# A change to a kernel

A Trainium2 kernel in raw Bass. Each change is traced through the code before it is run; then its result is given, and at the end why.

## The inputs

The reference program's inputs, by name, type and shape:

~~~text
L0_attn_a_u: float32 [16, 256, 128]
L0_attn_a_A_log: float32 [64]
L0_attn_a_D: float32 [128]
L0_attn_a_C_re: float32 [128, 64]
L0_attn_a_C_im: float32 [128, 64]
L0_attn_a_log_dt: float32 [128]
L0_attn_b_W_attn: float32 [768, 128]
L0_attn_b_W_proj: float32 [128, 512]
L0_ffn_Wg: float32 [128, 8]
L0_ffn_bg: float32 [8]
L0_ffn_W1: float32 [8, 128, 256]
L0_ffn_b1: float32 [8, 256]
L0_ffn_W2: float32 [8, 256, 128]
L0_ffn_b2: float32 [8, 128]
~~~

## The kernel

This version passes the check below. Parts that the changes do not touch are left out, as marked.

~~~python
import math
from contextlib import ExitStack
from dataclasses import dataclass
import numpy as np
import concourse.bass as bass
from concourse import mybir
F32 = mybir.dt.float32
F16 = mybir.dt.float16
U32 = mybir.dt.uint32
I32 = mybir.dt.int32
ALU = mybir.AluOpType
ACT = mybir.ActivationFunctionType
AX_X = mybir.AxisListType.X
P = 128
BATCH, SEQ, D = 16, 256, 128
HALVES = SEQ // P
TILES = BATCH * HALVES
STATES = 64
EXPERTS, HIDDEN = 8, 256
HBLK = HIDDEN // P
HEADS, SETS = 16, 4
HD = D // HEADS
EPS = 1e-5
FREQ = 2 * SEQ
BANK = 512
# ... lines 26 to 33 left out
FFN_CHUNKS = TILES // FFN_TILES
CH = FFN_TILES * P
QUADS, LANES = 4, 4
SLOT = 32
SCALE = 1.0 / math.sqrt(HD)
TILE = 3 * BANK
EARLY, LATE, ACROSS = range(3)
BLK = P // 2
STEPS_Q = (((EARLY, 0, 0), (EARLY, 1, BANK), (LATE, 2, 2 * BANK)),
           ((EARLY, 2, 0), (EARLY, 3, BANK), (LATE, 1, 2 * BANK)),
           ((ACROSS, 0, 0), (ACROSS, 1, BANK), (LATE, 3, 2 * BANK)),
           ((ACROSS, 2, 0), (ACROSS, 3, BANK), (LATE, 0, 2 * BANK)))
COLS = 2 * BANK + SETS * BLK
# ... lines 47 to 49 left out
STEPS_B = 4 * QUADS
SUMS_B = KINDS * QUADS
MASKS_Q = 3
PROBS = 8
# ... lines 54 to 67 left out
def dft_constants():
# ... lines 69 to 84 left out
    def by_sample(m):
        return np.ascontiguousarray(m.T.reshape(HALVES, P, m.shape[0]).transpose(1, 0, 2)).astype(np.float32)
# ... lines 87 to 104 left out
def build_in(nc, dr, out, ctx):
    def sb(name, shape, dt=F32, of=ctx):
        return of.enter_context(nc.sbuf_tensor(name, shape, dt))
    def sem(name):
        return ctx.enter_context(nc.semaphore(name))
    psum = ctx.enter_context(nc.psum_tensor("psum", [P, 8 * BANK], F32))
    def bank(n):
        return psum[:, n * BANK:(n + 1) * BANK]
    stream = sb("stream", [P, TILES, D])
    mixed = sb("mixed", [P, TILES, D])
# ... lines 115 to 124 left out
    rstd, offset = sb("rstd", [P, TILES]), sb("offset", [P, TILES])
# ... lines 126 to 139 left out
    wproj = sb("wproj", [P, SETS, D])
# ... lines 141 to 148 left out
    with ExitStack() as own:
# ... lines 150 to 154 left out
        folded = sb("folded", [P, 2, 2, BANK], of=own)
# ... lines 156 to 165 left out
        prod = sb("prod", [P, 2, 4, BANK], of=own)
        yhat = sb("yhat", [P, 2, 4, BANK], of=own)
    with ExitStack() as own:
        at_x = sb("at_x", [P, 2, 2, SEQ], F16, of=own)
        parts = sb("parts", [P, 2, 2, SETS + 2, SEQ], F16, of=own)
        qstack = sb("qstack", [P, 2, QUADS, SETS, SEQ], F16, of=own)
        kstack = sb("kstack", [P, 2, QUADS, SEQ], F16, of=own)
# ... lines 173 to 177 left out
        prob = sb("prob", [P, PROBS, TILE], of=own)
        o_tok = sb("o_tok", [P, 2, BANK], of=own)
        o_norm = sb("o_norm", [P, HALVES, 2 * 2 * LANES, SLOT], of=own)
        rden = sb("rden", [P, 2 * BOUNDED, QUADS, 2 * 2 * LANES, 2], of=own)
        o_rows = sb("o_rows", [P, HALVES, SETS, P], of=own)
# ... lines 183 to 205 left out
    scratch = nc.dram_tensor("qk_parts", [2, ROWS, QUADS, SETS + 2, SEQ], F16, kind="Internal").ap()
# ... lines 207 to 214 left out
    s_cols, s_small, s_forward, s_taps, s_inverse, s_w1, s_w2, s_expw, s_attw = (sem(n) for n in (
        "landed_tap_cols", "landed_small", "landed_forward", "landed_taps", "landed_inverse", "landed_w1", "landed_w2",
        "landed_expert_rows", "landed_attn_weights"))
    s_x = [sem(f"landed_x{i}") for i in range(CONV_CHUNKS)]
    s_kept, s_stored = sem("kept_x_stored"), sem("out_stored")
    SMALL, EXPW, ATTW = 2 * 16, 6 * 16, 2 * 16
    @dataclass
    class Norm:
# ... lines 223 to 225 left out
        rstd: object
        out: object
    def new_norm(tag):
        return Norm(*(sem(f"{tag}_{n}") for n in ("bn_stats", "bn_aggr", "var_eps", "rstd", "normed")))
    conv_norm, expert_norm, mixed_norm = new_norm("conv"), new_norm("expert"), new_norm("mixed")
    half_ready = sem("minus_half_set")
    dt_ready, z_ready, leaped, weight_zeroed, weight_ready, gridded, gridded_too, powered, tapped = (sem(n) for n in (
        "neg_a_dt", "z_ready", "leaped", "weight_zeroed", "weight_ready", "gridded", "gridded_by_gpsimd", "powered",
        "tapped"))
    ktap_copied, khat_up, khat_copied = sem("ktap_copied"), sem("khat_up"), sem("khat_copied")
    ktap_moved, skip_added = sem("ktap_moved"), sem("skip_added")
    rows_first, rows_second, taps_turned = sem("first_tap_rows"), sem("second_tap_rows"), sem("taps_turned")
    scaled, high_cut, w1_low, w2_low, qkv_low = (sem(n) for n in (
        "weights_scaled", "high_cut", "w1_low_cut", "w2_low_cut", "qkv_low_cut"))
    wg_high, wg_cut, logits_begun = sem("wg_high_cut"), sem("wg_cut"), sem("logits_begun")
    b2_scaled, b2_high, b2_cut = sem("b2_scaled"), sem("b2_high_cut"), sem("b2_cut")
    transformed, multiplied, combined, inverted, conv_out = (sem(n) for n in (
        "transformed", "multiplied", "combined", "inverted", "conv_out"))
    conv_negated, offset_ready, mean_negated, route_offset, conv_normed, fold_first, summed_up, differed = (sem(n) for n in (
        "conv_mean_negated", "offset_ready", "mean_negated", "route_offset", "conv_normed_by_scalar", "first_folded", "fold_sums", "fold_differences"))
    xt_up, xt_copied, xt_high, xt_low, logit_up, routed, gap_exp = (sem(n) for n in (
        "xt_up", "xt_copied", "xt_high", "xt_low", "logits_up", "routed", "gap_exp"))
    combt_up, combt_copied, base_up, based = (sem(n) for n in ("comb_t_up", "comb_t_copied", "base_up", "based"))
    last_down, last_accum = sem("last_expert_down"), sem("last_expert_accumulated")
    hid_up, relued, low_first, low_second, down_up, accum = (sem(n) for n in (
        "hidden_up", "relued", "low_first_half", "low_second_half", "down_up", "accumulated"))
    STEPS = 13
    STACK = 2 * 2 * LANES * 16
    ranged, range_up, counted, count_up, judged = (sem(n) for n in (
        "weight_ranged", "weight_range_up", "counted", "count_up", "judged"))
    zeroed, at_up, at_high, at_low, qkv_up, hi_done, lo_done, v_up, v_copied = (sem(n) for n in (
# ... lines 257 to 264 stand in the diff
    g_pe, g_act, g_dve, g_dma = (sem(n) for n in ("gen_tensor", "gen_scalar", "gen_vector", "gen_dma"))
    l_in, l_p, l_v, l_t, l_a, l_out = (sem(n) for n in (
        "loop_loads", "loop_tensor", "loop_vector", "loop_inverse", "loop_scalar", "loop_stores"))
    IN, PEN, VN, AN, OUTN = 16 * (2 + HALVES), 3, 5, 2, 16 * SETS
    @dataclass
    class Experts:
# ... lines 271 to 278 left out
    first = Experts(0, False, stream, mixed, hidden_first, hidden_parts_first, w1, w2)
    second = Experts(FFN_CHUNKS, False, stream, mixed, hidden_second, hidden_parts_second, w1, w2)
    gen_first = Experts(2 * FFN_CHUNKS, True, stream, mixed, hidden_whole, None, gen_w1, gen_w2)
    gen_second = Experts(3 * FFN_CHUNKS, True, stream, mixed, hidden_whole, None, gen_w1, gen_w2)
# ... lines 283 to 291 left out
    def vector_norm_eps(e, norm, i, t0, n):
        e.wait_ge(norm.agg, i + 1)
        e.tensor_scalar(vareps[:, t0:t0 + n], meanvar[:, t0:t0 + n, 1], EPS, None, ALU.add).then_inc(norm.eps, 1)
    def gpsimd_norm_rstd(e, norm, i, t0, n):
        e.wait_ge(norm.eps, i + 1)
        e.tensor_tensor(rstd[:, t0:t0 + n], vareps[:, t0:t0 + n], minus_half[:, t0:t0 + n], ALU.pow)\
         .then_inc(norm.rstd, 1)
    def vector_norm_tiles(e, norm, i, x, t0, n):
        e.wait_ge(norm.rstd, i + 1)
        for t in range(t0, t0 + n):
            last = e.tensor_scalar(normed[:, t, :], x[:, t, :], meanvar[:, t, 0:1], rstd[:, t:t + 1],
# ... lines 303 to 306 left out
    def vector_conv_stats(e, ch):
        tiles = range(ch * CONV_TILES, (ch + 1) * CONV_TILES)
        e.wait_ge(s_x[ch], 16)
        for t in tiles:
            last = e.bn_stats(stats[:, t, :], stream[:, t, :])
# ... lines 312 to 319 left out
    def gpsimd_conv_offset(e, ch):
        tiles = slice(ch * CONV_TILES, (ch + 1) * CONV_TILES)
        e.tensor_scalar(offset[:, tiles], meanvar[:, tiles, 0], -1.0, None, ALU.mult).then_inc(conv_negated, 1)
        e.wait_ge(conv_norm.rstd, ch + 1)
        e.wait_ge(conv_negated, ch + 1)
        e.tensor_tensor(offset[:, tiles], offset[:, tiles], rstd[:, tiles], ALU.mult).then_inc(offset_ready, 1)
    def scalar_conv_normed(e, ch):
        e.wait_ge(offset_ready, ch + 1)
        for t in range(ch * CONV_TILES, (ch + 1) * CONV_TILES):
            last = e.activation(normed[:, t, :], stream[:, t, :], ACT.Identity, scale=rstd[:, t:t + 1],
# ... lines 330 to 338 left out
    def vector_fold_first(e):
        wait_to_fold(e, 0)
        fold(e, 0, 0, ALU.add).then_inc(fold_first, 1)
        fold(e, 0, 1, ALU.subtract).then_inc(fold_first, 1)
    def gpsimd_fold(e, ch):
        wait_to_fold(e, ch)
        fold(e, ch, 0, ALU.add).then_inc(summed_up, 1)
# ... lines 346 to 348 left out
    def sync_loads(e):
        def load_x(i):
            tiles = slice(i * CONV_TILES, (i + 1) * CONV_TILES)
            e.dma_start(stream[:, tiles, :], x_tiles[:, tiles, :]).then_inc(s_x[i], 16)
# ... lines 353 to 372 left out
        e.dma_start(wproj[:], dr["w_proj_rows"]).then_inc(s_attw, 16)
    def sync_keep(e):
        for ch in range(CONV_CHUNKS):
            tiles = slice(ch * CONV_TILES, (ch + 1) * CONV_TILES)
            e.wait_ge(conv_out, HALVES * (ch + 1))
            e.dma_start(kept_x[:, tiles], stream[:, tiles]).then_inc(s_kept, 16)
# ... lines 379 to 402 left out
    def ktap_move(s, r):
        turned = psum[QUARTER * s:QUARTER * (s + 1), 4 * BANK:6 * BANK]
# ... lines 405 to 414 left out
    def vector_taps(e):
# ... lines 416 to 421 left out
        for j in range(2):
            rows = slice(j * STATES, (j + 1) * STATES)
            last = e.tensor_tensor(weight[rows, :, 0, :, j, :], leap[rows].rearrange("p q (g s) -> p g s q", s=2),
                                   tap_cols[rows, 0:2 * GROUPS].rearrange("p (g s a) -> p g s a", s=2, a=1).to_broadcast(
# ... lines 426 to 439 left out
        e.tensor_tensor(ktap[0:1, 0, :], ktap[0:1, 0, :], skip_d[:], ALU.add).then_inc(skip_added, 1)
        vector_conv_stats(e, 1)
        vector_fold_first(e)
    def tensor_taps(e):
        e.wait_ge(weight_ready, 1)
        for g in range(GROUPS):
# ... lines 446 to 449 left out
            last = e.matmul(psum[SLOT * lane:SLOT * (lane + 1), 6 * BANK + at:6 * BANK + at + 2 * QUARTER],
# ... lines 451 to 455 left out
        for half, landed in enumerate((rows_first, rows_second)):
            e.wait_ge(landed, 1)
            for n in range(LANES * half, LANES * (half + 1)):
                last = e.transpose(psum[:, 4 * BANK + n * P:4 * BANK + (n + 1) * P], tap_rows[:, n, :], eye[:])
# ... lines 460 to 471 left out
    qkv_flat = mixed[:, TILES - (SETS + 2):TILES, :].rearrange("p t m -> p (t m)")
# ... lines 473 to 498 left out
    def gpsimd_cut_biases(e):
        low = slice(COMB, 2 * COMB)
# ... lines 501 to 506 left out
    def gpsimd_low_weights(e, i, n):
        flat, (high, low) = CUTS[i]
        share = flat.shape[1] // CONV_CHUNKS
        cols = slice(n * share, (n + 1) * share)
# ... lines 511 to 538 left out
    def gpsimd_combine(e, ch, f):
# ... lines 540 to 545 left out
        e.tensor_tensor(yhat[:, s, 2 + f, :], prod[:, f, 2, :], prod[:, f, 3, :], ALU.add).then_inc(combined, 1)
# ... lines 547 to 562 left out
    def vector_residual(e, ch):
        halves = stream[:, ch * CONV_TILES:(ch + 1) * CONV_TILES, :].rearrange("p (b h) m -> p h b m", h=HALVES)
        added = [bank(4 + h).rearrange("p (b m) -> p b m", m=D) for h in range(HALVES)]
        if ch in APART:
            e.wait_ge(inverted, HALVES * ch + 1)
            e.tensor_tensor(halves, bank(4).rearrange("p (a b m) -> p a b m", a=1, m=D).to_broadcast(
                [P, HALVES, CONV_BATCHES, D]), halves, ALU.add).then_inc(conv_out, 1)
            e.wait_ge(inverted, HALVES * ch + 2)
            e.wait_ge(conv_out, HALVES * ch + 1)
            e.tensor_tensor(halves[:, 0], halves[:, 0], added[1], ALU.add)
            e.tensor_tensor(halves[:, 1], halves[:, 1], added[1], ALU.subtract).then_inc(conv_out, 1)
        else:
            for h in range(HALVES):
                e.wait_ge(inverted, HALVES * ch + h + 1)
                e.tensor_tensor(halves[:, h], added[h], halves[:, h], ALU.add).then_inc(conv_out, 1)
    def bias_bank(m, ch):
        return bank(6) if m is second and ch == 0 else bank(7)
    def vector_route_stats(e, m, ch):
        if m is second:
            e.wait_ge(attn_done, FFN_TILES * (ch + 1))
        vector_norm_stats(e, expert_norm, m.at + ch, m.x, ch * FFN_TILES, FFN_TILES)
    def gpsimd_route_rstd(e, m, ch):
        gpsimd_norm_rstd(e, expert_norm, m.at + ch, ch * FFN_TILES, FFN_TILES)
    def vector_route_normed(e, m, ch):
        if m is second:
            e.wait_ge(at_up, FFN_TILES // HALVES * (ch + 1))
        vector_norm_out(e, expert_norm, m.at + ch, m.x, ch * FFN_TILES, FFN_TILES)
    def gpsimd_route_offset(e, ch):
        tiles = slice(ch * FFN_TILES, (ch + 1) * FFN_TILES)
        e.tensor_scalar(offset[:, tiles], meanvar[:, tiles, 0], -1.0, None, ALU.mult).then_inc(mean_negated, 1)
        e.wait_ge(expert_norm.rstd, ch + 1)
        e.wait_ge(mean_negated, ch + 1)
        e.tensor_tensor(offset[:, tiles], offset[:, tiles], rstd[:, tiles], ALU.mult).then_inc(route_offset, 1)
    def scalar_route_normed_half(e, ch, half):
        e.wait_ge(route_offset, ch + 1)
        for t in range(2 * half, 2 * (half + 1)):
            t += ch * FFN_TILES
            last = e.activation(normed[:, t, :], stream[:, t, :], ACT.Identity, scale=rstd[:, t:t + 1],
                                bias=offset[:, t:t + 1])
        if half:
            last.then_inc(expert_norm.out, 1)
# ... lines 604 to 606 left out
    def vector_second_normed_half(e, ch, half):
        t0 = ch * FFN_TILES
        if half == 0:
            e.wait_ge(at_up, FFN_TILES // HALVES * (ch + 1))
            vector_norm_tiles(e, expert_norm, second.at + ch, second.x, t0, FFN_TILES // 2)
        else:
            vector_norm_out(e, expert_norm, second.at + ch, second.x, t0 + FFN_TILES // 2, FFN_TILES // 2)
    def tensor_xt(e, m, ch):
        n = m.at + ch
        e.wait_ge(expert_norm.out, n + 1)
# ... lines 617 to 633 left out
    def vector_xt_beside(e):
        n = second.at
# ... lines 636 to 643 left out
    def tensor_logits(e, m, ch):
# ... lines 645 to 653 left out
        for i in range(FFN_TILES):
            tile = slice(i * P, (i + 1) * P)
# ... lines 656 to 663 left out
    def vector_top(e, m, ch):
# ... lines 665 to 667 left out
        if logits_whole(m, ch):
            e.tensor_tensor(logits[:, s], bias_bank(m, ch)[:, 0:FFN_TILES * EXPERTS].rearrange("p (t e) -> p t e", e=EXPERTS),
                            bias, ALU.add).then_inc(routed, 1)
        else:
            made = bias_bank(m, ch)[:, 0:2 * FFN_TILES * EXPERTS].rearrange("p (t k e) -> p t k e", k=2, e=EXPERTS)
            e.scalar_tensor_tensor(out=logits[:, s], in0=made[:, :, 0], scalar=1.0 / WG_SCALE, in1=bias, op0=ALU.mult,
                                   op1=ALU.add).then_inc(logits_begun, 1)
            e.wait_ge(logits_begun, n - 1 if m is first else n - (2 if ch == 0 else 3) + 1)
            e.scalar_tensor_tensor(out=logits[:, s], in0=made[:, :, 1], scalar=1.0 / WG_SCALE, in1=logits[:, s],
                                   op0=ALU.mult, op1=ALU.add).then_inc(routed, 1)
# ... lines 678 to 690 left out
    def vector_pick(e, m, ch):
        n, s = m.at + ch, ch % 2
        at = STEPS * n
        e.wait_ge(routed, at + 3)
        e.wait_ge(gap_exp, n + 1)
        e.tensor_scalar(wpair[:, s, 1, :], gap[:, s, :], 1.0, None, ALU.add).then_inc(routed, 1)
# ... lines 697 to 704 left out
    def vector_comb(e, m, ch):
        n, s = m.at + ch, ch % 2
        at = STEPS * n
# ... lines 708 to 716 left out
        e.tensor_tensor(comb[:, s], pick[:, s, 0], pick[:, s, 1], ALU.add).then_inc(routed, 1)
# ... lines 718 to 759 left out
    def vector_base(e, m, ch):
# ... lines 761 to 763 left out
        e.scalar_tensor_tensor(out=m.y[:, t0:t0 + FFN_TILES, :], in0=bias_bank(m, ch).rearrange("p (t m) -> p t m", m=D),
                               scalar=1.0 if m.whole else 1.0 / B2_SCALE, in1=m.x[:, t0:t0 + FFN_TILES, :],
                               op0=ALU.mult, op1=ALU.add).then_inc(based, 1)
    def tensor_up(e, m, ch, ex):
# ... lines 768 to 773 left out
        for k in range(HBLK):
# ... lines 775 to 777 left out
            cols = slice(k * P, (k + 1) * P)
# ... lines 779 to 805 left out
    def gpsimd_low(e, m, ch, ex):
# ... lines 807 to 809 left out
        e.tensor_tensor(m.hidden_parts[:, r, 1, 1, :], m.hidden[:, r, 1, :], m.hidden_parts[:, r, 0, 1, :],
                        ALU.subtract).then_inc(low_second, 1)
# ... lines 812 to 814 left out
    def is_last(m, ch, ex):
        return m is second and (ch, ex) == (FFN_CHUNKS - 1, EXPERTS - 1)
# ... lines 817 to 820 left out
    def tensor_down(e, m, ch, ex):
# ... lines 822 to 826 left out
        else:
            e.wait_ge(low_first, i + 1)
            e.wait_ge(low_second, i + 1)
# ... lines 830 to 835 left out
        if down_bank(m, i) == 6:
            e.wait_ge(lo_done, 6)
# ... lines 838 to 846 left out
    def vector_accumulate(e, m, ch, ex):
# ... lines 848 to 854 left out
        for t in range(FFN_TILES):
# ... lines 856 to 859 left out
            last = e.scalar_tensor_tensor(out=m.y[:, t0 + t, :], in0=down_place(m, ch, ex, t),
                                          scalar=comb_y[:, s, t, ex:ex + 1], in1=m.y[:, t0 + t, :], op0=ALU.mult,
                                          op1=ALU.add)
# ... lines 863 to 865 left out
    def lagging(ch, ex):
        i = ch * EXPERTS + ex - LAG
        return divmod(i, EXPERTS) if i >= 0 else None
    TAIL = [divmod(FFN_CHUNKS * EXPERTS - LAG + i, EXPERTS) for i in range(LAG)]
    def vector_mixed_stats(e, ch):
        e.wait_ge(accum, EXPERTS * (ch + 1))
        vector_norm_stats(e, mixed_norm, ch, mixed, ch * FFN_TILES, FFN_TILES)
    def vector_mixed_normed_half(e, ch, half):
        t0 = ch * FFN_TILES
        if half == 0:
            e.wait_ge(xt_up, ch + 1)
            vector_norm_tiles(e, mixed_norm, ch, mixed, t0, FFN_TILES // 2)
        else:
            vector_norm_out(e, mixed_norm, ch, mixed, t0 + FFN_TILES // 2, FFN_TILES // 2)
    def gpsimd_mixed_rstd(e, ch):
        gpsimd_norm_rstd(e, mixed_norm, ch, ch * FFN_TILES, FFN_TILES)
    RANGE_STEPS = EXPERTS + 3
    def vector_range(e, step):
# ... lines 884 to 898 left out
        elif step == EXPERTS + 2:
            e.wait_ge(ranged, EXPERTS + 2)
            e.wait_ge(counted, 3)
            e.tensor_scalar(within[:], extents[:], W_MIN * WSCALE, None, ALU.is_ge).then_inc(ranged, 1)
# ... lines 903 to 917 left out
        last.then_inc(range_up, 1)
    def at_bank(b):
        return 7 if b == 0 else 6
    def tensor_at_x(e, b):
        e.wait_ge(mixed_norm.out, HALVES * b // FFN_TILES + 1)
        if b == 0:
# ... lines 924 to 931 stand in the diff
        e.transpose(to[:, P:3 * P].rearrange("p (l h t) -> p l h t", h=HALVES, t=BLK)[:, :, 0], normed[:, HALVES * b, :],
                    eye[:]).then_inc(at_up, 1)
    def at_source(b):
        return bank(at_bank(b))[:, BLK:BLK + SEQ]
    def scalar_at_x_high(e, b):
        e.wait_ge(at_up, b + 1)
# ... lines 938 to 949 left out
        return range(2 * j, min(2 * j + 2, SETS + 1))
    def tensor_qk(e, b, j):
        e.wait_ge(at_low, b + 1)
        if b == 0 and j == 0:
            e.wait_ge(xt_high, FFN_CHUNKS)
        elif b == 0 and j == 1:
# ... lines 956 to 962 stand in the diff
        to = bank(qkv_bank(b, j))
        for n, g in enumerate(qkv_sets(j)):
            for i, (w_part, x_part) in enumerate(PRODUCTS):
                last = e.matmul(to[:, n * SEQ:(n + 1) * SEQ], wqkv_parts[:, w_part, g, :], at_x[:, b % 2, x_part, :],
                                start=(i == 0), stop=(i == len(PRODUCTS) - 1))
        last.then_inc(qkv_up, 1)
# ... lines 969 to 972 left out
        at = (KEYS, SETS + 2 + SWAPPED) if part == 0 else (SWAPPED, SETS + 2 + KEYS)
# ... lines 974 to 976 left out
            return bank(qkv_bank(b, j)).rearrange("p (g t) -> p g t", t=SEQ)
        return bank(qkv_bank(b, j))[:, 0:SEQ].rearrange("p (a t) -> p a t", a=1).to_broadcast([P, 2, SEQ])
    def scalar_qk_high(e, b, j):
        e.wait_ge(qkv_up, 3 * b + j + 1)
        e.mul(qk_places(b, j, 0), qk_source(b, j), 1.0 / WSCALE).then_inc(hi_done, 1)
    def vector_qk_high(e, b, j):
# ... lines 983 to 988 stand in the diff
        high = qk_places(b, j, 0) if j < 2 else parts[:, b % 2, 0, KEYS:KEYS + 1, :].to_broadcast([P, 2, SEQ])
        e.scalar_tensor_tensor(out=qk_places(b, j, 1), in0=qk_source(b, j), scalar=1.0 / WSCALE, in1=high, op0=ALU.mult,
                               op1=ALU.subtract).then_inc(lo_done, 1)
    def sync_stack(e, b):
        s = b % 2
        e.wait_ge(lo_done, 3 * (b + 1))
        if b >= 2:
            e.wait_ge(s_stack[s], STACK * (b // 2))
        for c in range(QUADS):
# ... lines 998 to 1000 left out
        if b >= 2:
            e.wait_ge(scored, STEPS_B * (b - 1))
        for lane in range(LANES):
            rows = scratch[s, 2 * HD * lane:2 * HD * (lane + 1)]
            for twice in range(2):
                at = slice(SLOT * lane + 2 * HD * twice, SLOT * lane + 2 * HD * (twice + 1))
                e.dma_start(qstack[at, s].rearrange("p c g t -> p c (g t)"),
                            rows[:, :, 0:SETS, :].rearrange("p c g t -> p c (g t)")).then_inc(s_stack[s], 16)
                e.dma_start(kstack[at, s], rows[:, :, KEYS + twice, :]).then_inc(s_stack[s], 16)
    def tensor_v(e, b):
# ... lines 1011 to 1020 stand in the diff
                    rows = slice(BLK * late, BLK * (late + 1)) if kind == ACROSS else slice(0, P)
                    token = P * late + BLK if kind == ACROSS else P * kind
                    last = e.matmul(bank(6)[rows, kind * P:(kind + 1) * P],
                                    at_x[:, s, x_part, token:token + rows.stop - rows.start],
                                    wqkv_parts[:, w_part, SETS + 1, :], start=(i == 0), stop=(i == len(PRODUCTS) - 1))
        last.then_inc(v_up, 1)
    def v_moves(b):
        source = bank(6)[:, 0:3 * D].rearrange("p (k n d) -> p k n d", n=HEADS, d=HD)
        places = vstack[:, b % 2, :, :, :, 0:HD]
        for half in range(HALVES):
            rows = slice(BLK * half, BLK * (half + 1))
            yield places[rows, 0:2, :, half], source[rows, 0:2]
        yield places[:, ACROSS, :, 0], source[:, ACROSS]
    def scalar_v_first(e):
        e.wait_ge(v_up, 1)
        e.wait_ge(zeroed, 4)
        for place, source in v_moves(0):
            last = e.mul(place, source, 1.0 / WSCALE)
        last.then_inc(v_copied, 1)
# ... lines 1040 to 1045 stand in the diff
        last.then_inc(v_copied, 1)
    def step_of(n):
        return n // STEPS_B, n // 4 % QUADS, n % 4
    def tensor_scores(e, n):
        b, c, t = step_of(n)
        s, to = b % 2, psum[:, TILE * (n % 2):TILE * (n % 2 + 1)]
        if n >= 2:
            e.wait_ge(exped, n - 1)
# ... lines 1054 to 1058 left out
        if n % STEPS_B == 0:
            e.wait_ge(s_stack[s], STACK * (b // 2 + 1))
        for kind, lane, col in STEPS_Q[t]:
            at = slice(SLOT * lane, SLOT * (lane + 1))
            queries = qstack[at, s, c].rearrange("p g (l h q) -> p h l g q", h=HALVES, q=BLK)
            for half in range(HALVES):
                rows = slice(BLK * half, BLK * (half + 1))
                if kind == EARLY:
                    key, moving, place = BLK * half, queries[:, half], to[rows, col:col + BANK]
                elif kind == LATE:
                    key, moving, place = P + BLK * half, queries[:, half, 1], to[rows, col:col + SETS * BLK]
                else:
                    key, moving, place = P * half + BLK, queries[:, 0], to[rows, col:col + BANK]
                last = e.matmul(place, kstack[at, s, c, key:key + BLK], moving, start=True, stop=True)
        last.then_inc(scored, 1)
    def scalar_exp(e, n):
        if n >= PROBS:
            e.wait_ge(weighed, KINDS * ((n - PROBS) // 4 + 1))
# ... lines 1077 to 1112 stand in the diff
    def tensor_weigh(e, q, kind):
        b, c = divmod(q, QUADS)
        if kind == ACROSS:
            if c == 0:
                e.wait_ge(v_copied, b + 1)
            if q == 0:
                e.wait_ge(accum, EXPERTS * FFN_CHUNKS)
            else:
# ... lines 1121 to 1129 stand in the diff
                            vstack[:, b % 2, kind, c * LANES + lane].rearrange("p h r -> p (h r)"),
                            weights_of(q, kind, lane), start=(kind == ACROSS), stop=(kind == LATE))
        last.then_inc(weighed, 1)
    def vector_turn(e, t):
        b, c, _ = step_of(4 * t)
        r = t % 2
        e.wait_ge(weighed, KINDS * (t + 1))
        by_token = bank(7).rearrange("p (l g t) -> p g l t", l=2, t=BLK)
        e.transpose(o_tok[:, r, :].rearrange("p (g l t) -> p g l t", l=2, t=BLK), by_token).then_inc(turned, 1)
# ... lines 1139 to 1147 left out
    def vector_rows(e, b):
        e.wait_ge(o_normed, QUADS * (b + 1))
        if b:
            e.wait_ge(projected, HALVES * b)
        e.transpose(o_rows[:, 1].rearrange("p g t -> p (g t)"), o_norm[:, 1].rearrange("p n r -> p (n r)"))\
         .then_inc(rows_up, 1)
        blocks = o_norm[:, 0].rearrange("p (g l n) r -> p g l (n r)", g=SETS, l=2)
        rows = o_rows[:, 0].rearrange("p g (l t) -> p g l t", l=2)
        for late in range(2):
            last = e.transpose(rows[:, :, 1 - late], blocks[:, :, late])
        last.then_inc(rows_up, 1)
    def vector_bounds(e, i, upper):
        slots = slice(BOUNDED * (i % 2), BOUNDED * (i % 2 + 1))
        rd = rden[:, slots].rearrange("p b g n i -> p (b g n i)")
        if i == 0 and not upper:
            e.wait_ge(zeroed, 4)
        else:
            e.wait_ge(in_count, 2 * i + upper)
        if upper:
            e.scalar_tensor_tensor(out=in_bounds[:], in0=rd, scalar=RDEN_MAX, in1=in_bounds[:], op0=ALU.is_le,
                                   op1=ALU.mult).then_inc(in_count, 1)
# ... lines 1169 to 1182 stand in the diff
            e.wait_ge(routed, STEPS * FFN_CHUNKS + 1)
        elif b + 2 == BATCH:
            e.wait_ge(attn_done, HALVES * b + 1)
# ... lines 1186 to 1192 stand in the diff
        tile = HALVES * b + h
# ... lines 1194 to 1200 stand in the diff
        e.reduce_sum(good[:, 1:2], in_bounds[:], AX_X).then_inc(counted, 1)
    def vector_count(e):
        e.wait_ge(count_up, 1)
        e.reduce_sum(good[0:1, 0:1], bank(6)[0:1, 0:P], AX_X).then_inc(counted, 1)
        e.reduce_max(extents[:, 4:5], bank(6)[0:1, P:2 * P], AX_X).then_inc(counted, 1)
    def tensor_count(e):
        e.wait_ge(combt_copied, 2 * FFN_CHUNKS)
# ... lines 1208 to 1323 left out
    def tensor_first(e):
        e.wait_ge(s_attw, ATTW)
        for ch in range(FFN_CHUNKS):
            if ch == 4:
                e.wait_ge(qkv_low, CONV_CHUNKS)
            for ex in range(EXPERTS):
# ... lines 1330 to 1335 left out
                if ch + 1 < FFN_CHUNKS and turns_late(first, ch + 1) and ex == 6:
                    if ch + 1 == FFN_CHUNKS - 1:
                        e.wait_ge(lo_done, 3)
# ... lines 1339 to 1341 left out
                if ch + 1 < FFN_CHUNKS:
                    if (ch + 1, ex) == (FFN_CHUNKS - 1, 2):
                        e.wait_ge(at_low, 1)
                    if (ch + 1, ex) == (FFN_CHUNKS - 1, 7):
                        e.wait_ge(lo_done, 2)
# ... lines 1347 to 1390 left out
    def vector_first(e):
        e.wait_ge(s_attw, ATTW)
        for ch in range(FFN_CHUNKS):
            for ex in range(EXPERTS):
# ... lines 1395 to 1407 left out
                if ch == FFN_CHUNKS - 2:
                    if ex == 1:
                        vector_at_x_low(e, 0)
                    elif ex in (2, 3, 4):
                        vector_qk_low(e, 0, ex - 2)
                if ch == FFN_CHUNKS - 1:
                    if ex == 1:
                        vector_at_x_low(e, 1)
                    elif ex in (2, 3, 4):
                        vector_qk_low(e, 1, ex - 2)
        for due in TAIL:
            vector_accumulate(e, first, *due)
    def gpsimd_clear(e):
# ... lines 1421 to 1423 left out
        for half in range(HALVES):
            e.memset(vstack[BLK * half:BLK * (half + 1), :, 0:2, :, half, HD:HD + 1], 1.0).then_inc(zeroed, 1)
            e.wait_ge(zeroed, 2 + half)
# ... lines 1427 to 1443 left out
    def tensor_second(e):
        tensor_weigh(e, LAST // 4 - 1, ACROSS)
        tensor_up(e, second, 0, 0)
        tensor_weigh(e, LAST // 4 - 1, EARLY)
        tensor_up(e, second, 0, 1)
        tensor_weigh(e, LAST // 4 - 1, LATE)
        for ch in range(FFN_CHUNKS):
            for ex in range(EXPERTS):
                if ch or ex >= 2:
                    tensor_up(e, second, ch, ex)
                if (ch, ex) == (0, 0):
                    e.wait_ge(attn_done, HALVES * (BATCH - 1))
                    tensor_comb_t(e, second, 0)
                if (ch, ex) == (0, 1):
                    tensor_base(e, second, 0)
                if due := lagging(ch, ex):
                    tensor_down(e, second, *due)
# ... lines 1461 to 1463 left out
                if ch + 1 < FFN_CHUNKS:
                    if (ch + 1, ex) == (1, 2):
                        e.wait_ge(based, FFN_CHUNKS + 1)
                    if (ch + 1, ex) == (1, 3):
                        e.wait_ge(attn_done, HALVES * BATCH)
                    tensor_route(e, second, ch + 1, routing_step(ch + 1, ex))
# ... lines 1470 to 1472 left out
        for due in TAIL:
            tensor_down(e, second, *due)
    def scalar_second(e):
        e.wait_ge(scored, LAST)
        for ch in range(FFN_CHUNKS):
            for ex in range(EXPERTS):
                scalar_relu(e, second, ch, ex)
                if (ch, ex) == (0, 0):
                    scalar_comb_t(e, second, 0)
                if ch + 1 < FFN_CHUNKS:
                    scalar_route(e, second, ch + 1, routing_step(ch + 1, ex))
    def vector_second(e):
        for ch in range(FFN_CHUNKS):
            for ex in range(EXPERTS):
                vector_low(e, second, ch, ex)
# ... lines 1488 to 1490 left out
                if (ch, ex) == (0, 1):
                    vector_base(e, second, 0)
                if due := lagging(ch, ex):
                    vector_accumulate(e, second, *due)
                if (ch, ex) == (0, 2):
                    vector_attended(e, BATCH - 1, 0)
                    vector_attended(e, BATCH - 1, 1)
                if (ch, ex) in ((4, 3), (4, 4)):
                    vector_bounds(e, BATCH // BOUNDED - 1, ex - 3)
                if ch + 1 < FFN_CHUNKS:
                    vector_route(e, second, ch + 1, routing_step(ch + 1, ex))
                if (ch, ex) == (2, 4):
                    vector_route_stats(e, second, FFN_CHUNKS - 1)
# ... lines 1504 to 1515 left out
        for due in TAIL:
            vector_accumulate(e, second, *due)
    def gpsimd_second(e):
        for ch in range(FFN_CHUNKS):
            for ex in range(EXPERTS):
                gpsimd_low(e, second, ch, ex)
                if (ch, ex) == (2, 5):
                    gpsimd_route_rstd(e, second, FFN_CHUNKS - 1)
                if ch + 1 < FFN_CHUNKS:
                    gpsimd_route(e, second, ch + 1, routing_step(ch + 1, ex))
    STORED = 16 * (FFN_CHUNKS + 1)
    def sync_store_last(e):
        for t in range(0, FFN_TILES, FFN_TILES // 2):
            if t == 0:
                e.wait_ge(last_accum, FFN_TILES // 2)
            else:
                e.wait_ge(accum, 2 * EXPERTS * FFN_CHUNKS)
            at = slice(TILES - FFN_TILES + t, TILES - FFN_TILES // 2 + t)
            e.dma_start(out_tiles[:, at, :], mixed[:, at, :]).then_inc(s_stored, 16)
    def sync_store(e, m, ch, stored_of):
        t0 = ch * FFN_TILES
        e.wait_ge(accum, EXPERTS * (m.at + ch + 1))
# ... lines 1538 to 1554 stand in the diff
    def tensor_attention(e):
# ... lines 1556 to 1565 stand in the diff
                e.wait_ge(down_up, EXPERTS * FFN_CHUNKS)
            scalar_exp(e, n)
# ... lines 1568 to 1587 stand in the diff
            elif at in (9, 13):
                vector_mixed_normed_half(e, b // 2 + 2, at // 12)
        if b % 2 and b >= 3:
            if at == 1:
                vector_route_stats(e, second, (b - 3) // 2)
            elif at in (9, 13):
# ... lines 1594 to 1598 left out
        if b + 1 == BATCH:
            if at == 2:
                vector_xt_beside(e)
            elif at == 6:
                vector_top(e, second, 0)
            elif at == 10:
                vector_pick(e, second, 0)
            elif at == 13:
                vector_comb(e, second, 0)
    def vector_attention(e):
        for n in range(LAST):
            if n % 4 == 3 and n >= 4:
                vector_turn(e, n // 4 - 1)
            vector_beside(e, *STARTS[n])
# ... lines 1613 to 1624 stand in the diff
    def tensor_general_experts(e, m, weights_landed):
        e.wait_ge(g_weights, weights_landed)
        for ch in range(FFN_CHUNKS):
            tensor_xt(e, m, ch)
            tensor_logits(e, m, ch)
            tensor_comb_t(e, m, ch)
# ... lines 1631 to 1641 left out
    def vector_general_experts(e, m):
        for ch in range(FFN_CHUNKS):
# ... lines 1644 to 1650 left out
            if m is gen_first:
                e.wait_ge(accum, EXPERTS * (m.at + ch + 1))
                vector_norm_stats(e, mixed_norm, FFN_CHUNKS + ch, mixed, ch * FFN_TILES, FFN_TILES)
                vector_norm_out(e, mixed_norm, FFN_CHUNKS + ch, mixed, ch * FFN_TILES, FFN_TILES)
    def gpsimd_general_experts(e, m):
        for ch in range(FFN_CHUNKS):
            gpsimd_route_rstd(e, m, ch)
            if m is gen_first:
                gpsimd_norm_rstd(e, mixed_norm, FFN_CHUNKS + ch, ch * FFN_TILES, FFN_TILES)
    def sync_general(e):
        e.dma_start(stream[:], kept_x).then_inc(g_stream, 16)
# ... lines 1662 to 1664 left out
        e.wait_ge(mixed_norm.out, 2 * FFN_CHUNKS)
        e.dma_start(gen_masked[:], dr["c_masked"]).then_inc(g_dma, 16)
        for b in range(BATCH):
            heads = slice(b * HEADS, (b + 1) * HEADS)
# ... lines 1669 to 1689 left out
        for t in range(TILES):
            b, h = divmod(t, HALVES)
# ... lines 1692 to 1703 left out
    def tensor_general(e):
        tensor_general_experts(e, gen_first, 32)
        e.wait_ge(accum, GEN)
        e.wait_ge(mixed_norm.out, 2 * FFN_CHUNKS)
        for b in range(BATCH):
# ... lines 1709 to 1714 left out
            for g in range(SETS + 1):
                e.matmul(psum[:, (g + 1) * BANK:(g + 1) * BANK + SEQ], wqkv[:, g * D:(g + 1) * D], gen_xt[:], start=True,
                         stop=True)
            for h in range(HALVES):
                last = e.matmul(psum[:, (6 + h) * BANK:(6 + h) * BANK + D], gen_xt[:, h * P:(h + 1) * P],
# ... lines 1720 to 1722 left out
        with e.Fori(0, BH) as i:
            e.wait_ge(l_in, i * IN + IN)
            for g in range(SETS):
                for h in range(HALVES):
                    last = e.matmul(psum[:, g * BANK + h * SEQ:g * BANK + (h + 1) * SEQ], q_h[:, g, h * P:(h + 1) * P],
# ... lines 1728 to 1730 left out
            for g in range(SETS):
                for k in range(HALVES):
                    for h in range(HALVES):
                        at = (SETS + g) * BANK + (k * HALVES + h) * P
# ... lines 1735 to 1745 left out
        for t in range(TILES):
# ... lines 1747 to 1751 left out
            for g in range(SETS):
                last = e.matmul(psum[:, BANK:BANK + D], gen_rows[:, g * P:(g + 1) * P], wproj[:, g, :], start=(g == 0),
# ... lines 1754 to 1757 left out
    def scalar_general(e):
        scalar_general_experts(e, gen_first)
        e.wait_ge(accum, GEN)
        for b in range(BATCH):
# ... lines 1762 to 1766 left out
            for g in range(SETS + 1):
                e.copy(gen_qk[:, g, :], psum[:, (g + 1) * BANK:(g + 1) * BANK + SEQ])
            for h in range(HALVES):
                last = e.copy(gen_v[:, h, :], psum[:, (6 + h) * BANK:(6 + h) * BANK + D])
            last.then_inc(g_act, 1)
        e.wait_ge(g_dma, 16 + WROTE * BATCH)
        with e.Fori(0, BH) as i:
# ... lines 1774 to 1779 left out
            e.copy(turned_w[:].rearrange("p g n -> p (g n)"), psum[:, SETS * BANK:2 * SETS * BANK]).then_inc(l_a, 1)
# ... lines 1781 to 1785 left out
    def vector_general(e):
# ... lines 1787 to 1789 left out
        with e.Fori(0, BH) as i:
            e.wait_ge(l_p, i * PEN + 1)
            for g in range(SETS):
                last = e.tensor_tensor(raw[:, g], psum[:, g * BANK:g * BANK + HALVES * SEQ].rearrange(
                    "p (h k) -> p h k", k=SEQ), gen_masked[:], ALU.add)
# ... lines 1795 to 1806 left out
        for t in range(TILES):
            e.wait_ge(g_pe, 2 * BATCH + 2 * t + 2)
            e.tensor_tensor(stream[:, t, :], psum[:, BANK:BANK + D], mixed[:, t, :], ALU.add).then_inc(g_dve, 1)
# ... lines 1810 to 1822 left out
    def sync_program(e):
# ... lines 1824 to 1827 left out
        for ch in range(FFN_CHUNKS - 1):
            sync_store(e, second, ch, s_stored)
# ... lines 1830 to 1872 left out
def kernel(**inputs):
# ... lines 1874 to 1880 left out
    arrays["tap_cols"] = np.ascontiguousarray(np.concatenate(
        [c_re.reshape(P, 2 * GROUPS), np.broadcast_to(log_dt, c_re.shape).reshape(P, 2 * GROUPS),
# ... lines 1883 to 1885 left out
    arrays["w_proj_rows"] = np.ascontiguousarray(
        np.asarray(inputs["L0_attn_b_W_proj"]).T.reshape(SETS, QUADS, LANES, HD, D).transpose(2, 1, 3, 0, 4)
# ... lines 1888 to 1899 left out
    dr = {k: nc.dram_tensor(k, a.shape, mybir.dt.from_np(a.dtype), kind="ExternalInput").ap()
# ... lines 1901 to 1906 left out
~~~

## The check

Each version is built for the chip and then run in the instruction-level simulator with its race detector on. The run must end, and the outputs must be finite and agree with the reference within bounds. A version can fail by a data race, a semaphore race, a deadlock, NaN or inf, wrong values, a read of memory that it has not written, or a refusal by the build. The simulator fills memory that was never written with NaN and refuses most reads of bytes that still belong to an earlier tile.

## Change 1, to the kernel above

~~~diff
--- before.py
+++ after.py
@@ -257,8 +257,8 @@
         "v_zeroed", "at_x_up", "at_x_high", "at_x_low", "qkv_up", "qk_high", "qk_low", "v_up", "v_copied"))
     s_parts = [sem(f"parts_stored{i}") for i in range(2)]
     s_stack = [sem(f"stack_landed{i}") for i in range(2)]
-    scored, exped, half_masked, masked, weighed = (sem(n) for n in (
-        "scored", "exped", "second_half_masked", "masked", "weighed"))
+    scored, exped, masked, weighed = (sem(n) for n in (
+        "scored", "exped", "masked", "weighed"))
     turned, inverted_den, o_normed, rows_up, in_count, projected, attn_done = (sem(n) for n in (
         "out_turned", "den_inverted", "out_normed", "rows_turned", "range_counted", "projected", "attn_done"))
     g_stream, g_weights = sem("gen_stream_landed"), sem("gen_weights_landed")
@@ -924,8 +924,12 @@
             e.wait_ge(based, FFN_CHUNKS - 1)
         elif b == 2:
             e.wait_ge(accum, EXPERTS * FFN_CHUNKS - 1)
+        elif b == 3:
+            e.wait_ge(lo_done, 3 * b)
+        elif b > 3:
+            e.wait_ge(attn_done, HALVES * (b - 3))
         else:
-            e.wait_ge(v_copied, max(1, b - 1))
+            e.wait_ge(v_copied, 1)
         to = bank(at_bank(b))
         for at in (0, P + BLK):
             e.transpose(to[:, at:at + P], normed[:, HALVES * b + 1, :], eye[:])
@@ -956,7 +960,9 @@
             e.wait_ge(routed, STEPS * (FFN_CHUNKS - 1) + 1)
         elif b == 0:
             e.wait_ge(lo_done, 1)
-        elif j == 1 and b >= 3:
+        elif j == 1 and b == 2:
+            e.wait_ge(v_copied, b)
+        elif j == 1 and b > 2:
             e.wait_ge(attn_done, HALVES * (b - 3) + 1)
         elif j:
             e.wait_ge(lo_done, 3 * b + j)
@@ -983,6 +989,8 @@
         e.wait_ge(qkv_up, 3 * b + j + 1)
         if j == 0:
             e.wait_ge(s_parts[b % 2], 64 * (b // 2))
+        elif j == 2 and b > 2:
+            e.wait_ge(projected, HALVES * (b - 2))
         e.tensor_scalar(qk_places(b, j, 0), qk_source(b, j), 1.0 / WSCALE, None, ALU.mult).then_inc(hi_done, 1)
     def vector_qk_low(e, b, j):
         e.wait_ge(hi_done, 3 * b + j + 1)
@@ -1011,10 +1019,10 @@
         s = b % 2
         if b == 0:
             e.wait_ge(combt_copied, FFN_CHUNKS)
-        elif b == 1:
-            e.wait_ge(lo_done, 3 * (b + 2))
+        elif b + 1 < BATCH:
+            e.wait_ge(lo_done, 3 * (b + 1) + 1)
         else:
-            e.wait_ge(attn_done, HALVES * (b - 1))
+            e.wait_ge(attn_done, HALVES * (b - 2))
         for kind in (EARLY, LATE, ACROSS):
             for i, (w_part, x_part) in enumerate(PRODUCTS):
                 for late in range(2 if kind == ACROSS else 1):
@@ -1040,6 +1048,7 @@
     def vector_v(e, b):
         e.wait_ge(v_up, b + 1)
         if b >= 2:
+            e.wait_ge(projected, HALVES * (b - 2) + 1)
             e.wait_ge(weighed, SUMS_B * (b - 1))
         for place, source in v_moves(b):
             last = e.tensor_scalar(place, source, 1.0 / WSCALE, None, ALU.mult)
@@ -1077,36 +1086,31 @@
         e.wait_ge(scored, n + 1)
         e.activation(prob[:, n % PROBS, 0:COLS], psum[:, TILE * (n % 2):TILE * (n % 2) + COLS], ACT.Exp, scale=SCALE)\
          .then_inc(exped, 1)
-    def gpsimd_masked(e, kept, half):
-        sign = 1 if half else -1
-        return e.affine_select(kept, kept, [[0, n] for n in kept.shape[1:-1]] + [[sign, BLK]], ALU.is_ge, 0.0,
-                               base=BLK * half, channel_multiplier=-sign)
-    def mask_place(m):
+    def mask_place(m, rows):
         q, t = divmod(m, MASKS_Q)
         slot = (4 * q + t) % PROBS
         if t < 2:
-            return prob[:, slot].rearrange("p (n l g q) -> p n l g q", n=3, l=2, q=BLK)[:, :, 0]
-        return prob[:, slot:slot + 2, 2 * BANK:COLS].rearrange("p n (g q) -> p n g q", q=BLK)
-    def gpsimd_second_half_mask(e, m):
-        q, t = divmod(m, MASKS_Q)
-        e.wait_ge(exped, 4 * q + t + 1 + t // 2)
-        gpsimd_masked(e, mask_place(m), 0).then_inc(half_masked, 1)
-    def gpsimd_first_half_mask(e, m):
-        e.wait_ge(half_masked, m + 1)
-        gpsimd_masked(e, mask_place(m), 1).then_inc(masked, 1)
+            return prob[rows, slot].rearrange("p (n l g q) -> p n l g q", n=3, l=2, q=BLK)[:, :, 0]
+        return prob[rows, slot:slot + 2, 2 * BANK:COLS].rearrange("p n (g q) -> p n g q", q=BLK)
+    def gpsimd_half_mask(e, m, half):
+        kept, sign = mask_place(m, slice(BLK * half, BLK * (half + 1))), 1 if half else -1
+        e.affine_select(kept, kept, [[0, n] for n in kept.shape[1:-1]] + [[sign, BLK]], ALU.is_ge, 0.0, base=0,
+                        channel_multiplier=-sign).then_inc(masked, 1)
+    def root_of(b):
+        if b % 2 == 0 and b // 2 + 2 < FFN_CHUNKS:
+            return mixed_norm, b // 2 + 2
+        if b % 2 and b >= 3:
+            return expert_norm, second.at + (b - 3) // 2
     def gpsimd_mask(e, n):
         q, t = divmod(n, 4)
-        m = MASKS_Q * q
-        if t == 0:
-            gpsimd_second_half_mask(e, m)
-            if q:
-                gpsimd_first_half_mask(e, m - 1)
-        elif t == 1:
-            gpsimd_second_half_mask(e, m + 1)
-            gpsimd_first_half_mask(e, m)
-            gpsimd_first_half_mask(e, m + 1)
-        elif t == 3:
-            gpsimd_second_half_mask(e, m + 2)
+        if t != 2:
+            e.wait_ge(exped, n + 1)
+            gpsimd_half_mask(e, MASKS_Q * q + t - t // 2, 0)
+            if n == 0:
+                e.wait_ge(low_second, EXPERTS * FFN_CHUNKS)
+            elif n % STEPS_B == 7 and (root := root_of(n // STEPS_B)):
+                e.wait_ge(root[0].rstd, root[1] + 1)
+            gpsimd_half_mask(e, MASKS_Q * q + t - t // 2, 1)
     def weights_of(q, kind, lane):
         t, col = next((t, at) for t, held in enumerate(STEPS_Q) for of, head, at in held if (of, head) == (kind, lane))
         return prob[:, (4 * q + t) % PROBS, col:col + (SETS * BLK if kind == LATE else BANK)]
@@ -1121,9 +1125,9 @@
                 e.wait_ge(turned, q)
             e.wait_ge(exped, 4 * (q + 1))
         elif kind == EARLY:
-            e.wait_ge(masked, MASKS_Q * q + 2)
+            e.wait_ge(masked, HALVES * (MASKS_Q * q + 2))
         else:
-            e.wait_ge(masked, MASKS_Q * (q + 1))
+            e.wait_ge(masked, HALVES * MASKS_Q * (q + 1))
         to = bank(7)[:, SETS * BLK:BANK] if kind == LATE else bank(7)
         for lane in range(LANES):
             last = e.matmul(to[SLOT * lane:SLOT * (lane + 1)],
@@ -1169,14 +1173,18 @@
         else:
             e.scalar_tensor_tensor(out=in_bounds[:], in0=rd, scalar=RDEN_MIN, in1=in_bounds[:], op0=ALU.is_ge,
                                    op1=ALU.mult).then_inc(in_count, 1)
-    def project_bank(b):
-        return bank(6) if b + 1 < BATCH else bank(7)
+    def project_place(b, h):
+        if b + 1 == BATCH:
+            return bank(7)[:, h * P:(h + 1) * P]
+        return bank(6)[:, 3 * P:4 * P]
     def tensor_project(e, b, h):
         e.wait_ge(rows_up, HALVES * b + h + 1)
-        if b + 3 < BATCH:
-            e.wait_ge(lo_done, 3 * (b + 3) + (3 if h else 1))
+        if b + 3 < BATCH and h == 0:
+            e.wait_ge(lo_done, 3 * (b + 3) + 1)
+        elif b + 3 < BATCH:
+            e.wait_ge(lo_done, 3 * (b + 3) + 2)
         elif b + 3 == BATCH and h == 0:
-            e.wait_ge(v_copied, BATCH - 1)
+            e.wait_ge(attn_done, HALVES * b)
         elif b + 3 == BATCH:
             e.wait_ge(attn_done, HALVES * b + 1)
         elif b + 2 == BATCH and h == 0:
@@ -1186,7 +1194,7 @@
         else:
             e.wait_ge(turned, BATCH * QUADS)
         for g in range(SETS):
-            last = e.matmul(project_bank(b)[:, h * P:(h + 1) * P], o_rows[:, 1 - h, g, :], wproj[:, g, :],
+            last = e.matmul(project_place(b, h), o_rows[:, 1 - h, g, :], wproj[:, g, :],
                             start=(g == 0), stop=(g == SETS - 1))
         last.then_inc(projected, 1)
     def vector_attended(e, b, h):
@@ -1194,7 +1202,7 @@
         e.wait_ge(projected, tile + 1 if b + 1 < BATCH else HALVES * (b + 1))
         if b == 0:
             e.wait_ge(s_kept, 16 * CONV_CHUNKS)
-        e.tensor_tensor(stream[:, tile, :], project_bank(b)[:, h * P:(h + 1) * P], mixed[:, tile, :], ALU.add)\
+        e.tensor_tensor(stream[:, tile, :], project_place(b, h), mixed[:, tile, :], ALU.add)\
          .then_inc(attn_done, 1)
     def vector_count_rows(e):
         e.wait_ge(in_count, 2 * BATCH // BOUNDED)
@@ -1538,17 +1546,20 @@
         e.dma_start(out_tiles[:, t0:t0 + FFN_TILES, :], mixed[:, t0:t0 + FFN_TILES, :]).then_inc(stored_of, 16)
     LAST = BATCH * STEPS_B
     STARTS = [divmod(n, STEPS_B) for n in range(LAST)]
+    QK_AT = (4, 11, 15)
+    def projects_at(b):
+        return (7, 15) if b + 1 < BATCH else (10, 14)
     def tensor_beside(e, b, at):
-        if b and at == 0:
-            tensor_v(e, b)
         if b + 2 < BATCH and at == 2:
             tensor_at_x(e, b + 2)
-        if b + 2 < BATCH and at in (4, 8, 12):
-            tensor_qk(e, b + 2, at // 4 - 1)
-        if b and at in (6 if b + 1 < BATCH else 10, 14):
-            tensor_project(e, b - 1, at // 14)
+        if b + 2 < BATCH and at in QK_AT:
+            tensor_qk(e, b + 2, QK_AT.index(at))
+        if b + 1 < BATCH and at == 7:
+            tensor_v(e, b + 1)
+        if b and at in projects_at(b):
+            tensor_project(e, b - 1, projects_at(b).index(at))
         if b + 1 == BATCH and at == 2:
-            e.wait_ge(v_copied, BATCH)
+            e.wait_ge(attn_done, HALVES * (b - 1))
             tensor_xt(e, second, 0)
         if b + 1 == BATCH and at == 6:
             tensor_logits(e, second, 0)
@@ -1556,10 +1567,10 @@
         for n in range(LAST):
             if n > 2:
                 tensor_scores(e, n)
-            tensor_beside(e, *STARTS[n])
             if n >= 4:
                 for kind in (SUMS_Q if n < (BATCH - 2) * STEPS_B else SUMS_LAST)[n % 4]:
                     tensor_weigh(e, n // 4 - 1, kind)
+            tensor_beside(e, *STARTS[n])
     def scalar_attention(e):
         for n in range(LAST):
             if n == 2:
@@ -1568,20 +1579,20 @@
             if n == LAST - STEPS_B + 9:
                 scalar_gap(e, second, 0)
     def vector_beside(e, b, at):
-        if b and at == 0:
-            vector_v(e, b)
         if b + 2 < BATCH and at == 2:
             vector_at_x_high(e, b + 2)
             vector_at_x_low(e, b + 2)
-        if b + 2 < BATCH and at in (4, 8, 12):
-            vector_qk_high(e, b + 2, at // 4 - 1)
-            vector_qk_low(e, b + 2, at // 4 - 1)
+        if b + 2 < BATCH and at in QK_AT:
+            vector_qk_high(e, b + 2, QK_AT.index(at))
+            vector_qk_low(e, b + 2, QK_AT.index(at))
+        if b + 1 < BATCH and at == 7:
+            vector_v(e, b + 1)
         if b and at == 5:
             vector_rows(e, b - 1)
         if b >= BOUNDED and b % BOUNDED == 1 and at in (6, 13):
             vector_bounds(e, b // BOUNDED - 1, at // 13)
-        if b and at in (6 if b + 1 < BATCH else 10, 14):
-            vector_attended(e, b - 1, at // 14)
+        if b and at in projects_at(b):
+            vector_attended(e, b - 1, projects_at(b).index(at))
         if b % 2 == 0 and b // 2 + 2 < FFN_CHUNKS:
             if at == (1 if b else 3):
                 vector_mixed_stats(e, b // 2 + 2)
@@ -1613,12 +1624,14 @@
     def gpsimd_attention(e):
         for n in range(LAST):
             b, at = STARTS[n]
-            if at == 8 and b % 2 == 0 and b // 2 + 2 < FFN_CHUNKS:
+            if at == 6 and root_of(b):
+                e.wait_ge(masked, HALVES * MASKS_Q * (n // 4) + HALVES * 2)
+            if at == 6 and b % 2 == 0 and b // 2 + 2 < FFN_CHUNKS:
                 gpsimd_mixed_rstd(e, b // 2 + 2)
-            if at == 8 and b % 2 and b >= 3:
+            if at == 6 and b % 2 and b >= 3:
                 gpsimd_route_rstd(e, second, (b - 3) // 2)
             gpsimd_mask(e, n)
-        gpsimd_first_half_mask(e, MASKS_Q * QUADS * BATCH - 1)
+        e.wait_ge(masked, HALVES * MASKS_Q * QUADS * BATCH)
     MAIN = 2 * FFN_CHUNKS * EXPERTS
     GEN = 3 * FFN_CHUNKS * EXPERTS
     WROTE = 16 * (SETS + 1 + HALVES)
~~~

### Trace

1. The hunks in order.
- The semaphore `half_masked` is removed.
- `tensor_at_x` gets new bank 6 waits for b = 3 and b > 3.
- `tensor_qk` j = 1 gets a new wait at b = 2.
- `vector_qk_high` j = 2 waits on `projected`.
- `tensor_v` has new `lo_done`/`attn_done` thresholds.
- `vector_v` waits on `projected`.
- The masks become two 64-partition Pool selects that both increment `masked`.
- `tensor_weigh` doubles its `masked` thresholds.
- `project_place` puts both halves in columns 384:512 of bank 6, and in bank 7 for the last batch.
- `tensor_project` gets new thresholds.
- Q/K moves to steps 4, 11, 15, V(b+1) to 7, and projection to 7, 15.
- The weigh is issued before `tensor_beside`.
- Pool's roots move from step 8 to 6, with extra waits.

2. Bank 6 traffic in a middle block b, in PE order:
- at 2, `tensor_at_x(b+2)`, columns 0:320;
- at 4, Q/K j=0, 0:512;
- at 7, V(b+1) 0:384, then project(b-1,0) 384:512;
- at 11, Q/K j=1, 0:512;
- at 15, Q/K j=2 0:256, then project(b-1,1) 384:512.

The Trainium skill's PSUM page says that a PE write and a Vector read in one bank and quadrant collide even at disjoint columns. Every PE write therefore needs the previous reader finished, and every read needs all PE writes issued beside it finished.

3. Does `tensor_at_x` follow the last reader? For b=4 (block 2), the last reader is `vector_attended(0,1)`, making `attn_done` 2; the wait is 2*(4-3)=2. For b=3 (block 1), block 0 had no projection, so its last reader is low part j=2 of batch 2, `lo_done` 9; the wait is 3*3=9. For b=15 (block 13), the wait is 24, which is attended(11,1) in block 12. For b=1 the threshold stays 1, and b=2 is untouched. All three match.

4. At step 7 of block b, V(b+1) waits `lo_done >= 3*(b+2)+1`: 7 in block 0, which is Q/K(2,0). Project(b-1,0) is then issued while the V result waits to be read. Can `vector_v` read during that projection? For b_v = b+1 it waits `projected >= 2*(b-1)+1`, exactly project(b-1,0). In block 5, b_v=6, the wait is 9, and project(4,0) is the ninth. Block 0 has no projection and b_v=1 skips the wait. The read is ordered.

5. The projection's `start=True` clears the bank's written bits. V's groups all ended earlier in PE order, and clearing leaves data alone, so the V values survive. The same holds at step 15 for Q/K j=2.

6. Step 11: for b'=b+2>2, the wait is `attn_done >= 2*(b'-3)+1 = 2*(b-1)+1`, attended(b-1,0), which Vector executes after `vector_v`. For b'=2 it is `v_copied >= 2`, V(1). Step 15: Q/K j=2 waits `lo_done >= 3b'+2`, project(b-1,1) waits the same count, and `vector_qk_high` j=2 waits `projected >= 2*(b'-2)=2b`, the count after project(b-1,1). For b'=3 that is 2. So both writes finish before the read.

7. The last blocks. Block 13: project(12,0) waits `lo_done` 46, Q/K(15,0). Block 14: V(15) waits `attn_done >= 26`, attended(12,1); project(13,0) waits 26; `vector_v(15)` waits `projected` 27, its own companion; project(13,1) waits 27. Block 15: `tensor_xt` waits 28, attended(13,1); project(14,0) at 10 waits `routed` after the logits are read; h=1 waits 29. The layout change leaves bank 7 for b=15 as it was.

8. Is there a cycle? In Vector's step 7, `vector_v` waits for project(b-1,0), which needs `rows_up` from `vector_rows` at Vector step 5. Vector's turn at step 7 needs all three weighs of q=4b, and these now precede PE's beside at 7. At 15, PE weighs first, Vector turns, then PE issues Q/K and the projection, and Vector consumes them. The ACROSS weigh at 16b+8 or later needs `turned` 4b+1, made by Vector before its beside at 7. No cycle appears. The exact kinds in `SUMS_Q` and `SUMS_LAST` are left out, but each is confined to n//4-1.

9. `vstack` and `at_x` lifetimes. `vector_v(b+1)` overwrites parity (b+1)%2, last used by batch b-1, and waits `weighed >= 12*b`. The weighs of q=4b-1 are issued at PE steps 16b..16b+3, before 7. V(b+1) reads `at_x` parity b+1; the next writer of that parity is behind `at_up` of batch b+3, issued by PE later. Q/K j=2 at 15 also precedes that parity's next transpose in block b+2. The zero fill was awaited by `scalar_v_first`, whose `v_copied` is awaited by `tensor_at_x(1)`.

10. Mask arithmetic. The old half 0 kept p-q >= 0 and passed rows 64 up whole; the new one runs rows 0..63 with the same sign and base 0. The old half 1 kept 64+q-p >= 0; the new one starts at row 64 with base 0, q-p' >= 0 if the channel counts from the operand's start. The Trainium skill does not say how this select counts channels; the dropped `BLK` base is consistent with relative counting. Slots: t=0,1,3 map to m=0,1,2 of the quad, and t=3 waits `exped >= 4q+4`, covering both slots 4q+2 and 4q+3.

11. Mask counts: after t=1, `masked` is 6q+4, the EARLY threshold; after t=3 it is 6(q+1), the LATE threshold. For n=6, 6*1+4=10 increments exist already. `low_second >= 64` at n=0 is Pool's own earlier count. The root at step 6 needs `eps` after Vector's stats at 1 (3 in block 0), both before it. `root[1]+1` names the root just issued: mixed 3 at b=0, expert 9 at b=3. No hang.

12. Could half 0 of mask m+2 count ahead of half 1 of mask m+1? The halves use Pool cores 0-3 and 4-7, and the GPSIMD page says that cores are not held together across instructions. `exped >= 4q+4` orders nothing against `masked`. If completions could swap, an EARLY weigh would meet 6q+4 one mask short. But every Pool instruction completes only when all eight cores signal, idle ones included by a dummy request, and each core handles its queue in order, so completion of the later one implies the earlier one's share was passed. This closes the swap, though only as far as an idle core's signal is in queue order, leaving some risk of a semaphore race.

13. Roots moved earlier: `rstd` is overwritten only after `eps`, which Vector produces after its previous readers. Normed halves at 9 and 13 still follow. `half_masked` has no other printed user.

14. Weighing: bank 6 and the queues check out at every trip tried. The riskiest new access is Vector's V read beside the projection in bank 6, closed by `e.wait_ge(projected, HALVES * (b - 2) + 1)`. The residual doubts are the shared `masked` count across Pool halves and the channel origin. The forecast is a pass.

Verdict before the run: it passes the check (chance of passing: 70 in 100).

### Result

The version passed the check. It also gave the right result on a Trainium2 chip.

## Why change 1 passed

A near version failed with a data race:

~~~text
RaceCondition: Serialization hazard (Pool instruction with Q7 core 4 reading SBUF partitions 64-79 then Pool instruction with Q7 core 0 reading SBUF partitions 64-79): the earlier instruction is Pool instruction #154 and engine Pool is only synchronized with Pool instructions through #152 when the current instruction issues; two Q7 cores both reading, or both writing, the same 16 SBUF partitions at the same time can corrupt data and hang the Pool engine (seen on trn2 hardware). Make the Pool engine wait for the earlier instruction's completion before it issues the current one.
Earlier instruction:
[cut]
~~~

From that version to this one (the hunks that bear on the fault; one other is left out):

~~~diff
--- before.py
+++ after.py
@@ -1097,10 +1097,19 @@
         e.affine_select(kept, kept, [[0, n] for n in kept.shape[1:-1]] + [[sign, BLK]], ALU.is_ge, 0.0, base=0,
                         channel_multiplier=-sign).then_inc(masked, 1)
+    def root_of(b):
+        if b % 2 == 0 and b // 2 + 2 < FFN_CHUNKS:
+            return mixed_norm, b // 2 + 2
+        if b % 2 and b >= 3:
+            return expert_norm, second.at + (b - 3) // 2
     def gpsimd_mask(e, n):
         q, t = divmod(n, 4)
         if t != 2:
             e.wait_ge(exped, n + 1)
-            for half in range(HALVES):
-                gpsimd_half_mask(e, MASKS_Q * q + t - t // 2, half)
+            gpsimd_half_mask(e, MASKS_Q * q + t - t // 2, 0)
+            if n == 0:
+                e.wait_ge(low_second, EXPERTS * FFN_CHUNKS)
+            elif n % STEPS_B == 7 and (root := root_of(n // STEPS_B)):
+                e.wait_ge(root[0].rstd, root[1] + 1)
+            gpsimd_half_mask(e, MASKS_Q * q + t - t // 2, 1)
     def weights_of(q, kind, lane):
         t, col = next((t, at) for t, held in enumerate(STEPS_Q) for of, head, at in held if (of, head) == (kind, lane))
@@ -1616,4 +1625,6 @@
         for n in range(LAST):
             b, at = STARTS[n]
+            if at == 6 and root_of(b):
+                e.wait_ge(masked, HALVES * MASKS_Q * (n // 4) + HALVES * 2)
             if at == 6 and b % 2 == 0 and b // 2 + 2 < FFN_CHUNKS:
                 gpsimd_mixed_rstd(e, b // 2 + 2)
@@ -1621,4 +1632,5 @@
                 gpsimd_route_rstd(e, second, (b - 3) // 2)
             gpsimd_mask(e, n)
+        e.wait_ge(masked, HALVES * MASKS_Q * QUADS * BATCH)
     MAIN = 2 * FFN_CHUNKS * EXPERTS
     GEN = 3 * FFN_CHUNKS * EXPERTS
~~~

The sensitive place is the Pool queue where a full-width instruction meets a half-width mask. In a Pool compute instruction the cores are counted from the operand's start partition. `mask_place(m, slice(BLK * half, BLK * (half + 1)))` with half 1 starts at 64, so core 0 reads partitions 64-79. A full-width instruction reads them with core 4. The GPSIMD page says consecutive Pool instructions are no barrier between cores; the message adds that two cores reading the same 16 partitions is itself a hazard.

The near version issued both halves with only the `exped` wait, and the run stopped with core 4 in Pool instruction #154, then core 0. The pair is likely the last `gpsimd_low` and the first upper half, which `e.wait_ge(low_second, EXPERTS * FFN_CHUNKS)` (64) now separates.

The other boundaries get waits too: `e.wait_ge(root[0].rstd, root[1] + 1)` before the upper half at step 7; the `masked` wait of 6q+4 before a root at step 6; and `masked` 384 before `gpsimd_second`. Lower halves use cores 0-3 on 0-63, as full-width work does, so they need no wait. What removing any one of the other three waits would give is not run.

The trace in hindsight. The forecast was right, but the real hazard was never examined. Step 12 is false: "The halves use Pool cores 0-3 and 4-7". Both use cores 0-3, the upper half from start partition 64; its swap worry therefore rested on a wrong map. Step 11 checked the `low_second` 64 and `rstd` waits only for hangs and missed what they order. Step 14 is false in "The riskiest new access is Vector's V read": it is the upper half mask after full-width Pool work.

The bank 6 counts in steps 3 to 7 (2, 9, 24; 7, 9; 46, 26 to 29) recount correctly. Step 10 guessed the channel origin; the correct result supports relative counting. Step 8 left `SUMS_Q` and `SUMS_LAST` unseen; the run ended without deadlock.

To carry over. When a Pool instruction is split by partition range, map its cores from each operand's start partition, and at every switch between full-width and offset instructions on the same partitions check for a completion wait, even for two reads.
